# Mixture-of-experts layer with conditioned top-2 routing, shared expert, leaky ReLU gates

A Trainium2 kernel in raw Bass, and a series of changes to it. Each change is traced through the code, then its result is given.

The kernel computes router logits for eight token groups, picks two experts per token on the vector engine, and builds a slot map for the expert tiles on the tensor engine. Meanwhile three early groups pass through the shared expert in twelve steps, and nineteen weight chunks are staged and split into a high part (scalar engine) and low part (vector engine); all but the shared down chunk are squared and summed across partitions first, and scaled in the split. An expert loop over `TILES` slot tiles follows, then the remaining shared groups with the combination of the gathered expert rows. Buffers are reused heavily: the eight PSUM banks carry several names each, and `wexp` holds routing scratch and staging areas before the last experts' weights. Every engine queue is written by hand, and counted semaphores such as `hi_ok`, `lo_ok`, `h_ok` and `p_ok` order them.

## The inputs

The reference program's inputs, by name, type and shape:

~~~text
x: float32 [8, 512, 512]
cond_64: float32 [8, 64]
L0_cond_wt: float32 [8, 512]
L0_cond_wg: float32 [8, 64]
L0_cond_w_gate: float32 [8, 512, 256]
L0_cond_w_up: float32 [8, 512, 256]
L0_cond_w_down: float32 [8, 256, 512]
L0_cond_sw_gate: float32 [512, 512]
L0_cond_sw_up: float32 [512, 512]
L0_cond_sw_down: float32 [512, 512]
~~~

## The kernel

This version passes the check below. Parts that the changes do not touch are left out, as marked.

~~~python
import concourse.bass as bass
from concourse import mybir
from contextlib import ExitStack
P = 128
T, H, NE, M, SM, G = 4096, 512, 8, 256, 512, 64
KH = H // P
KM = M // P
KS = SM // P
TOPK = 2
GT = 512
NG = T // GT
TPG = GT // P
NC = T // P
EARLY = 3
U = 4
TILES = -(-(T * TOPK // P + NE - 1) // U) * U
SLOPE = 0.01
SG, SU, SD, FIRST_E = 0, 1, 2, 3
CHUNKS = FIRST_E + 2 * NE
GU_PART = KH * 2 * M
DN_PART = KM * H
E_SIZE = 2 * (GU_PART + DN_PART)
STEP_CHUNKS = [[], [2], [3], [4], [5], [], [], [6], [10], [11, 12], [13, 14], [15, 16]]
DOWN_CHUNKS = [[], [7, 8, 9], [17, 18]]
LOADS = [[5, 6, 7, 8], [9, 10, 11, 12, 13], [14, 15, 16, 17, 18]]
ROOM_OF = {5: 2, 6: 3, 7: 4, 8: 5, 9: 6, 10: 7, 11: 8, 12: 9, 13: 10, 15: 11, 16: 13, 17: 12, 18: 15}
HOTS_STEP = 4
POOL_LEAKY = 2 * KS
C_ID, C_TRI, C_IOTA, C_REV, C_SCAN, C_TOK, C_W = 0, 128, 256, 384, 392, 648, 680
def moe_kernel(nc, x, xT, wtT, wgT, condT, w_gate, w_up, w_down, sw_gate, sw_up, sw_down, consts, out):
    F32, F32R, F16, BF16, I32 = (mybir.dt.float32, mybir.dt.float32r, mybir.dt.float16, mybir.dt.bfloat16,
                                 mybir.dt.int32)
    ALU, ACT, AX = mybir.AluOpType, mybir.ActivationFunctionType, mybir.AxisListType
    xT_v = xT.rearrange("(k p) t -> p k t", p=P)
    wtT_v = wtT.rearrange("(k p) e -> p k e", p=P)
    ctx = ExitStack()
    with ctx:
        def sb(name, shape, dt=F32):
            return ctx.enter_context(nc.sbuf_tensor(name, shape, dt))
        def under(name, shape, dt):
            with nc.sbuf_tensor(name, shape, dt) as t:
                return t
        def sem(name):
            return ctx.enter_context(nc.semaphore(name))
        def sems(name, n):
            return [sem(f"{name}{i}") for i in range(n)]
        WIDE = EARLY
        X_TURN = 1
        assert U == KH
        YW = 2 * TPG
        YB = 4
        slot_rows = nc.dram_tensor("slot_rows", (TILES * P, H), F32, kind="Internal").ap()
# ... lines 53 to 57 left out
        def gu_part(e, part):
            at = e * E_SIZE + part * GU_PART
            return wexp16[:, at:at + GU_PART]
        def dn_part(e, part):
            at = e * E_SIZE + 2 * GU_PART + part * DN_PART
            return wexp16[:, at:at + DN_PART]
# ... lines 64 to 92 left out
        X = CHUNKS
# ... lines 94 to 107 left out
        xhl_late = htx[:, 0:2048].bitcast(F16).rearrange("p (s k t) -> p s k t", s=2, k=KH)
        xa_late = htx[:, 2048:4096].rearrange("p (k t) -> p k t", k=KH)
        area1 = sb("area1", [P, 2048])
        area2 = sb("area2", [P, 2048])
        xg = area1[:, :].rearrange("p (b h) -> p b h", b=U)
        z = area1[:, :].rearrange("p (b h) -> p b h", b=TPG)
        ysb = area2[:, :].rearrange("p (b h) -> p b h", b=U)
        yg = wexp[:, 4096:4096 + YB * TOPK * H].rearrange("p (b k h) -> p b k h", b=YB, k=TOPK)
        def flat(v):
            return v.rearrange("p c h -> p (c h)")
        def stage(n):
            if n < 2:
                return flat(acc[:, n * TPG:(n + 1) * TPG, :])
            if n == 14:
                return hot_t[:, 2 * E_SIZE // 2 - DN_PART:2 * E_SIZE // 2]
            if n == 15:
                return area1[:, :]
            if n == 16:
                return hot_t[:, 3 * E_SIZE // 2 - DN_PART:3 * E_SIZE // 2]
            if n == 17:
                return area2[:, :]
            if n == 18:
                return area1[:, 1024:2048]
            return (area1[:, :], area2[:, :], hot_t[:, 3 * E_SIZE // 2 - 2048:3 * E_SIZE // 2])[(n - 2) % 3]
        def x_router(g):
            at = 5 * E_SIZE // 2 + (g - 4) * KH * GT
            return (flat(xa), xb[:, :], htx[:, 0:2048], htx[:, 2048:4096])[g] if g < 4 else wexp[:, at:at + KH * GT]
        def squared(n):
            return [q for q in ((n + 1, n + 2) if n == SD else (n + 2,)) if q < CHUNKS]
        def early(g):
            return isinstance(g, int) and g < EARLY
        scr = wexp[:, 4 * E_SIZE // 2:5 * E_SIZE // 2]
        hot_t = wexp[:, 5 * E_SIZE // 2:]
# ... lines 141 to 145 left out
        def s3(i):
            return scr[:, i * 256:(i + 1) * 256].rearrange("p (c e) -> p c e", e=NE)
        logit, prob, keep, eq = s3(0), s3(1), s3(2), s3(3)
        hot1, hot2, rank, tmp = s3(4), s3(5), s3(6), s3(7)
        cnt_ec = scr[:, 2048:2304].rearrange("p (e c) -> p e c", e=NE)
        cum_ec = scr[:, 2304:2560].rearrange("p (e c) -> p e c", e=NE)
        small = scr[:, 2560:2880].rearrange("p (n c) -> p n c", n=10)
        etmp = scr[:, 2880:2920].rearrange("p (n e) -> p n e", n=5)
        eint = scr[:, 2920:2928].bitcast(I32)
        row_i = scr[:, 2944:3072].bitcast(I32).rearrange("p (n c) -> p n c", n=2 * TOPK)
        member = sb("member", [P, NC, NE], BF16)
        tile_cmp = sb("tile_cmp", [P, TILES, NE])
        bank = [ctx.enter_context(nc.psum_tensor(f"bank{i}", [P, 512], F32)) for i in range(8)]
        ps_g, ps_u, ps_p = bank[0:2], bank[2:4], bank[4:8]
        ps_x, ps_gu, ps_h, ps_y = bank[0:2], bank[2:4], bank[4:6], bank[6:8]
        ps_lt, ps_bias, ps_log, ps_rank, ps_cnt, ps_map = bank[6:8], bank[4], bank[5], bank[4], bank[6], bank[1]
        wt_in, cst_in = sem("wt_in"), sem("cst_in")
        xt_in = sems("xt_in", NG)
        xa_in = sem("xa_in")
        ch_in = sems("ch_in", 4)
        x_in = sem("x_in")
        cast = sem("cast")
        bias_mm, bias_ok = sem("bias_mm"), sem("bias_ok")
        lt_mm, lt_ok, log_tr = sem("lt_mm"), sem("lt_ok"), sem("log_tr")
        r_step = sem("r_step")
        exp_in, exp_ok = sem("exp_in"), sem("exp_ok")
        member_ok, rank_mm, tokens_ok, route_ok = sem("member_ok"), sem("rank_mm"), sem("tokens_ok"), sem("route_ok")
        counts_ok, rows_ok, hots_ok, map_mm, map_ok = sem("counts_ok"), sem("rows_ok"), sem("hots_ok"), sem("map_mm"), sem("map_ok")
        xsq_act, xsq_dve, xsum_ok, xall_ok, xscale_ok = sem("xsq_act"), sem("xsq_dve"), sem("xsum_ok"), sem("xall_ok"), sem("xscale_ok")
        sq_ok, all_ok, scale_ok, hi_ok, lo_ok = sem("sq_ok"), sem("all_ok"), sem("scale_ok"), sem("hi_ok"), sem("lo_ok")
        xhi_ok, xlo_ok = sem("xhi_ok"), sem("xlo_ok")
        gu_mm, gs_ok, slope_ok, lg_ok, h_ok, hhi_ok, hlo_ok = (sem("gu_mm"), sem("gs_ok"), sem("slope_ok"), sem("lg_ok"), sem("h_ok"),
                                                     sem("hhi_ok"), sem("hlo_ok"))
        p_mm, p_ok = sem("p_mm"), sem("p_ok")
        eidx_ok, xg_in = sem("eidx_ok"), sems("xg_in", U)
        ex_tr, exhi_ok, exlo_ok, eg_mm, eg_ok, elg_ok, eh_ok = (sem("ex_tr"), sem("exhi_ok"), sem("exlo_ok"), sem("eg_mm"),
# ... lines 182 to 203 left out
        def chunk_arrived(n):
            return 16 * sum(len(chunk_loads(i)) for i in range(n % 4, n + 1, 4))
# ... lines 206 to 216 left out
        def _(sp):
            def load_chunk(n):
                if n == 4:
                    sp.wait_ge(lt_mm, NG)
                    sp.wait_ge(xsq_act, NG // 2)
                    sp.wait_ge(xsq_dve, NG // 2)
                if n == 14:
                    sp.wait_ge(map_mm, 1)
                if n in ROOM_OF:
                    sp.wait_ge(hi_ok, ROOM_OF[n] + 1)
                    sp.wait_ge(lo_ok, ROOM_OF[n] + 1)
                for dst, src in chunk_loads(n):
                    sp.dma_start(dst, src).then_inc(ch_in[n % 4], 16)
            sp.dma_start(wt_sb[:, :, :], wtT_v).then_inc(wt_in, 16)
            for j, g in enumerate(order):
                sp.dma_start(x_router(g).rearrange("p (k t) -> p k t", k=KH), xT_v[:, :, g * GT:(g + 1) * GT]
                             ).then_inc(xt_in[g], 16)
                if j == 0:
                    sp.dma_start(wg_sb[:, :], wgT).then_inc(cst_in, 16)
                    sp.dma_start(cond_sb[:, :], condT).then_inc(cst_in, 16)
                    sp.dma_start(cst[:, :], consts).then_inc(cst_in, 16)
                if j == 1:
                    load_chunk(SG)
                if j == 3:
                    load_chunk(SU)
            load_chunk(SD)
            load_chunk(FIRST_E)
            load_chunk(FIRST_E + 1)
            sp.wait_ge(lo_ok, 2)
            sp.wait_ge(hi_ok, 2)
            for g in range(EARLY):
                if g < EARLY - 1:
                    sp.dma_start(acc[:, g * TPG:(g + 1) * TPG, :],
                                 x[g * GT:(g + 1) * GT, :].rearrange("(c p) h -> p c h", p=P)).then_inc(x_in, 16)
                sp.wait_ge(xhi_ok, g * KH + KH)
                sp.wait_ge(xlo_ok, g * KH + KH)
                if g < EARLY - 1:
                    sp.dma_start(xa, xT_v[:, :, (g + 1) * GT:(g + 2) * GT]).then_inc(xa_in, 16)
                else:
                    sp.dma_start(xa, x[g * GT:(g + 1) * GT, :].rearrange("(c p) h -> p c h", p=P)).then_inc(x_in, 16)
                for n in LOADS[g]:
                    load_chunk(n)
            sp.wait_ge(p_mm, EARLY * TPG)
            sp.dma_start(xa_late, xT_v[:, :, EARLY * GT:(EARLY + 1) * GT]).then_inc(xa_in, 16)
            with sp.Fori(0, TILES // U) as j:
                for b in range(U):
                    sp.wait_ge(ey_ok, j * U + (b + 1))
                    sp.dma_start(slot_rows[bass.ds((j * U + b) * P, P), :], ysb[:, b, :]).then_inc(y_out[b], 16)
            def late(g, first=False, last=False, first_old=None, q0=None):
                for t in range(TPG):
                    if not first:
                        sp.wait_ge(z_out[t], g * 16 - 16 * EARLY)
                    sp.dma_start(z[:, t, :], x[bass.ds((g * TPG + t) * P, P), :]).then_inc(z_in[t], 16)
                if not last:
                    sp.wait_ge(xhi_ok, g * KH + KH)
                    sp.wait_ge(xlo_ok, g * KH + KH)
                    sp.dma_start(xa_late, xT_v[:, :, bass.ds(g * GT + GT, GT)]).then_inc(xa_in, 16)
                if first_old is not None:
                    for o in range(TPG):
# ... lines 276 to 278 left out
                for t in range(TPG):
                    sp.wait_ge(p_ok, g * TPG + (t + 1))
                    sp.dma_start(out[bass.ds((g * TPG + t) * P, P), :], z[:, t, :]).then_inc(z_out[t], 16)
            sp.wait_ge(ex_tr, TILES)
# ... lines 283 to 291 left out
        def _(pool):
            def times_token(k):
                pool.wait_ge(hots_ok, k + 1)
                nc.gpsimd.tensor_tensor(hot_v[k], hot_v[k], cst[:, C_TOK:C_TOK + NC].unsqueeze(2)
                                        .to_broadcast([P, NC, TILES]), ALU.mult).then_inc(tokens_ok, 1)
            def all_sum(n):
                pool.wait_ge(sq_ok, n + 1)
                nc.gpsimd.partition_all_reduce(sq_all[:, n:n + 1], squares[:, n:n + 1], P, bass.bass_isa.ReduceOp.add).then_inc(all_ok, 1)
# ... lines 300 to 303 left out
            def sums(n):
                for q in squared(n):
                    pool.wait_ge(sq_ok, q)
                    nc.gpsimd.partition_all_reduce(sq_all[:, q:q + 1], squares[:, q:q + 1], P,
                                                   bass.bass_isa.ReduceOp.add).then_inc(all_ok, 1)
            for g in range(EARLY):
                for m in range(KS):
# ... lines 311 to 317 left out
                    nc.gpsimd.tensor_tensor(ht_early[:, 1, m, :], gs[:, m % 2, :], ht_early[:, 0, m, :], ALU.subtract
                                            ).then_inc(hlo_ok, 1)
                    for n in STEP_CHUNKS[s]:
                        sums(n)
                for n in DOWN_CHUNKS[g]:
                    sums(n)
            def index_x(i, b):
                nc.gpsimd.tensor_copy(idx_e[:, b:b + 1], slot_tok[:, bass.ds(i, 1)]).then_inc(eidx_ok, 1)
            def gather_x(b):
                nc.gpsimd.indirect_dma_start(out=xg[:, b, :], out_offset=None, in_=x,
                                             in_offset=bass.IndirectOffsetOnAxis(ap=idx_e[:, b:b + 1], axis=0)
                                             ).then_inc(xg_in[b], 16)
            def turn_x(j, b):
                i = j * U + b
                pool.wait_ge(ex_tr, i - (U - 2))
                pool.wait_ge(eidx_ok, i + 1)
                index_x(i + 1, (b + 1) % U)
                gather_x(b)
# ... lines 336 to 355 left out
            def index_y(c, b):
                nc.gpsimd.tensor_copy(idx_c[:, b, :], pos[:, :, bass.ds(c, 1)].rearrange("p k o -> p (k o)")).then_inc(cidx_ok, 1)
            def gather_y(n, b):
                for k in range(TOPK):
                    nc.gpsimd.indirect_dma_start(out=yg[:, b, k, :], out_offset=None, in_=slot_rows,
                                                 in_offset=bass.IndirectOffsetOnAxis(ap=idx_c[:, n:n + 1, k:k + 1]
                                                                                     .rearrange("p n k -> p (n k)"), axis=0)
                                                 ).then_inc(yg_in[b], 16)
            def turn_y(q, n, c_next):
                if not isinstance(q, int) or q >= YB:
                    pool.wait_ge(comb_ok, q - (YB - 1))
                pool.wait_ge(cidx_ok, q + 1)
                index_y(c_next, (n + 1) % YW)
                gather_y(n, n % YB)
            def wide_order(g, old):
                return [c for t in range(TPG) for c in (g * TPG + t, old + t)] + [g * TPG + TPG]
# ... lines 372 to 388 left out
        def _(act):
            A, C = nc.scalar.activation, ACT.Copy
            def square(n):
                act.wait_ge(ch_in[n % 4], chunk_arrived(n))
                v, high, _ = chunk_parts(n)
                A(high.bitcast(BF16), v, ACT.Square, accum_out=squares[:, n:n + 1]).then_inc(sq_ok, 1)
            def high(n):
                v, hi, _ = chunk_parts(n)
                if n == SD:
                    act.wait_ge(ch_in[n % 4], chunk_arrived(n))
                    A(hi, v, C).then_inc(hi_ok, 1)
                else:
                    act.wait_ge(scale_ok, n + 1 - (n > SD))
                    A(hi, v, C, scale=scale[:, n:n + 1]).then_inc(hi_ok, 1)
            def squares_behind(n):
                for q in squared(n):
                    if q == FIRST_E + 8:
                        act.wait_ge(route_ok, 1)
                    if q == FIRST_E + 10:
                        act.wait_ge(map_mm, 1)
                    if q in (16, 18):
                        act.wait_ge(lo_ok, q - 1)
                    square(q)
            for j in range(1, NG, 2):
                act.wait_ge(xt_in[order[j]], 16)
                if j > 1:
                    act.wait_ge(xsq_act, j // 2)
                A(dump[0], x_router(order[j]), ACT.Square, accum_out=x_squares[:, j:j + 1]).then_inc(xsq_act, 1)
                if j == 1:
                    act.wait_ge(cst_in, 48)
# ... lines 419 to 426 left out
            def x_high(g):
                src, dst = (xa, xhl_early) if early(g) else (xa_late, xhl_late)
                if isinstance(g, int) and g == 0:
                    act.wait_ge(xscale_ok, 1)
                    act.wait_ge(lt_mm, order.index(1) + 1)
                else:
                    act.wait_ge(xa_in, g * 16)
                    act.wait_ge(gu_mm, g * KS)
                for k in range(KH):
                    A(dst[:, 0, k, :], src[:, k, :], C, scale=scale[:, X:X + 1]).then_inc(xhi_ok, 1)
            def shared_gate(s, b, first=False):
                act.wait_ge(gu_mm, s + 1)
                if not first:
                    act.wait_ge(hlo_ok, s - 1)
                pool_leaky = isinstance(s, int) and s < POOL_LEAKY
                A(gs[:, b, :], ps_g[b][:, :], ACT.Relu if pool_leaky else C, scale=inv_sh[:, 0:1]).then_inc(gs_ok, 1)
                if pool_leaky:
                    A(sloped[:, s % KS, :], ps_g[b][:, :], ACT.Relu, scale=inv_sh[:, 2:3]).then_inc(slope_ok, 1)
            def h_high(s, m, ht):
                act.wait_ge(h_ok, s + 1)
                A(ht[:, 0, m, :], gs[:, m % 2, :], C).then_inc(hhi_ok, 1)
# ... lines 448 to 464 left out
            def x_high_e(i, b):
                act.wait_ge(ex_tr, i + 1)
                A(xts[:, b, 0, :], ps_x[b][:, :], C, scale=scale[:, X:X + 1]).then_inc(exhi_ok, 1)
            def gate_out(i, b, first=False):
                act.wait_ge(eg_mm, i + 1)
                if not first:
                    act.wait_ge(hsq_ok, i - 1)
                A(ge[:, b, :], ps_gu[b][:, 0:M], C, scale=inv_gu[:, bass.ds(i, 1)]).then_inc(eg_ok, 1)
            def h_square(i, b, b4):
                act.wait_ge(eh_ok, i + 1)
                A(ge[:, b, :], he[:, b, :], ACT.Square, accum_out=h_sq[:, b4:b4 + 1]).then_inc(hsq_ok, 1)
            def h_high_e(i, b):
                act.wait_ge(eh_tr, i + 1)
                A(hts[:, b, 0, :], ps_h[b][:, 0:M], C).then_inc(ehhi_ok, 1)
            def y_rows(i, b, b4, stored):
                act.wait_ge(ey_mm, i + 1)
                if stored is not None:
                    act.wait_ge(y_out[b4], stored)
                A(ysb[:, b4, :], ps_y[b][:, :], C, scale=y_scale[:, b4:b4 + 1]).then_inc(ey_ok, 1)
            def turn(j, last=False):
                static = isinstance(j, int)
                for b in range(U):
# ... lines 487 to 523 left out
        def _(dve):
            step = [0]
            def then(ins):
                step[0] += 1
                ins.then_inc(r_step, 1)
                dve.wait_ge(r_step, step[0])
            def bc(v):
                return v.unsqueeze(2).to_broadcast([P, NC, NE])
            V = nc.vector
            TWO23 = float(1 << 23)
            def power(sq, ex, sc, iv):
                then(V.tensor_scalar(ex, sq.bitcast(I32), 24, None, ALU.logical_shift_right))
                V.tensor_scalar(sc.bitcast(I32), ex, -TWO23, 204 * TWO23, ALU.mult, ALU.add)
                return V.tensor_scalar(iv.bitcast(I32), ex, TWO23, 50 * TWO23, ALU.mult, ALU.add)
            def chunk_scale(n):
                dve.wait_ge(all_ok, n + 1 - (n > SD))
                c = slice(n, n + 1)
                power(sq_all[:, c], half_exp[:, c], scale[:, c], inv[:, c]).then_inc(scale_ok, 1)
            def chunk_low(n):
                v, hi, lo = chunk_parts(n)
                dve.wait_ge(hi_ok, n + 1)
                if n == SD:
                    V.tensor_tensor(lo, v, hi, ALU.subtract).then_inc(lo_ok, 1)
                else:
                    V.scalar_tensor_tensor(lo, v, scale[:, n:n + 1], hi, ALU.mult, ALU.subtract).then_inc(lo_ok, 1)
            def x_scale():
                dve.wait_ge(xsq_act, NG // 2)
                dve.wait_ge(xsq_dve, NG // 2)
                V.tensor_reduce(squares[:, X:X + 1], x_squares[:, :], AX.X, ALU.add).then_inc(xsum_ok, 1)
                dve.wait_ge(xall_ok, 1)
                then(power(sq_all[:, X:X + 1], half_exp[:, X:X + 1], scale[:, X:X + 1], inv[:, X:X + 1]))
                then(V.tensor_scalar(inv_sh[:, 0:2], inv[:, SG:SU + 1], inv[:, X:X + 1], None, ALU.mult))
                V.tensor_scalar(inv_sh[:, 2:3], inv_sh[:, 0:1], -SLOPE, None, ALU.mult).then_inc(xscale_ok, 1)
            for j, g in enumerate(order):
                if j % 2 == 0:
                    dve.wait_ge(xt_in[g], 16)
                    if j:
                        dve.wait_ge(xsq_dve, j // 2)
                    V.scalar_tensor_tensor(dump[1], x_router(g), 1.0, x_router(g), ALU.mult, ALU.mult,
                                           accum_out=x_squares[:, j:j + 1]).then_inc(xsq_dve, 1)
                if j == 0:
                    dve.wait_ge(bias_mm, 1)
                    V.tensor_copy(bias_sb[:, :], ps_bias[0:NE, 0:NG]).then_inc(bias_ok, 1)
                    dve.wait_ge(bias_ok, 1)
                if j == NG - 1:
                    x_scale()
                dve.wait_ge(lt_mm, j + 1)
                if j >= 2:
                    dve.wait_ge(log_tr, j - 1)
                V.tensor_scalar(lt[:, j % 2, :], ps_lt[j % 2][0:NE, :], bias_sb[:, g:g + 1], 0.5,
                                ALU.add, ALU.mult).then_inc(lt_ok, 1)
                if j == 1:
# ... lines 576 to 581 left out
            def x_low(g):
                src, dst = (xa, xhl_early) if early(g) else (xa_late, xhl_late)
                for k in range(KH):
                    dve.wait_ge(xhi_ok, g * KH + (k + 1))
                    V.scalar_tensor_tensor(dst[:, 1, k, :], src[:, k, :], scale[:, X:X + 1], dst[:, 0, k, :],
                                           ALU.mult, ALU.subtract).then_inc(xlo_ok, 1)
# ... lines 588 to 602 left out
            then(V.tensor_tensor(hot1, rev, bc(r1), ALU.is_equal))
            def second_choice():
                then(V.scalar_tensor_tensor(keep, hot1, -2.0, prob, ALU.mult, ALU.add))
                then(V.tensor_reduce(m2, keep, AX.X, ALU.max))
                then(V.tensor_tensor(eq, keep, bc(m2), ALU.is_equal))
                then(V.tensor_tensor(eq, eq, rev, ALU.mult))
                then(V.tensor_reduce(r2, eq, AX.X, ALU.max))
                then(V.tensor_tensor(hot2, rev, bc(r2), ALU.is_equal))
                V.tensor_tensor(member[:, :, :], hot1, hot2, ALU.add).then_inc(member_ok, 1)
            end = etmp[:, 2]
            def weights():
                then(V.tensor_tensor(wsum, m1, m2, ALU.add))
                then(V.tensor_scalar(wsum, wsum, 1e-20, None, ALU.add))
                then(V.reciprocal(wsum, wsum))
                V.tensor_tensor(wts[:, 0, :], m1, wsum, ALU.mult)
                V.tensor_tensor(wts[:, 1, :], m2, wsum, ALU.mult)
            def counts():
                dve.wait_ge(rank_mm, 1)
                V.tensor_copy(rank, ps_rank[:, 0:NC * NE].rearrange("p (c e) -> p c e", e=NE))
                V.tensor_copy(cnt_ec, ps_cnt[:, 0:NC * NE].rearrange("p (c e) -> p e c", e=NE)).then_inc(counts_ok, 1)
                dve.wait_ge(counts_ok, 1)
            def positions():
                cnt_f = cnt_ec.rearrange("p e c -> p (e c)")
                cum_f = cum_ec.rearrange("p e c -> p (e c)")
                then(V.tensor_tensor_scan(cum_f, cst[:, C_SCAN:C_SCAN + NE * NC], cnt_f, 0.0, ALU.mult, ALU.add))
                then(V.tensor_tensor(cnt_ec, cum_ec, cnt_ec, ALU.subtract))
                then(V.tensor_tensor(rank, rank, cnt_ec.rearrange("p e c -> p c e"), ALU.add))
# ... lines 630 to 640 left out
            def slots():
# ... lines 642 to 653 left out
                V.tensor_copy(tile_exp[:, :], tile_f[0:1, :]).then_inc(route_ok, 1)
            def tile_hots():
                tb = [P, TILES, NE]
                then(V.tensor_tensor(tile_cmp[:, :, :], cst[:, C_IOTA:C_IOTA + NE].unsqueeze(1).to_broadcast(tb),
                                     tile_f[:, :].unsqueeze(2).to_broadcast(tb), ALU.is_equal))
            def tile_scales():
                tb = [P, TILES, NE]
                prod = gs_t[:, 0:TILES * NE].rearrange("p (t e) -> p t e", e=NE)
                dve.wait_ge(hlo_ok, EARLY * KS)
                igu = inv[:, FIRST_E:CHUNKS:2]
                idn = inv[:, FIRST_E + 1:CHUNKS:2]
                for src, dst in ((igu, inv_gu), (idn, inv_dn)):
                    then(V.tensor_tensor(prod, tile_cmp[:, :, :], src.unsqueeze(1).to_broadcast(tb), ALU.mult))
                    then(V.tensor_reduce(dst[:, :], prod, AX.X, ALU.add))
                V.tensor_scalar(inv_gu[:, :], inv_gu[:, :], inv[:, X:X + 1], None, ALU.mult).then_inc(tiles_ok, 1)
                dve.wait_ge(tiles_ok, 1)
            def hot_tiles(k):
                V.tensor_tensor(hot_v[k], cst[:, C_IOTA:C_IOTA + TILES].unsqueeze(1).to_broadcast([P, NC, TILES]),
                                row_f[:, TOPK + k].unsqueeze(2).to_broadcast([P, NC, TILES]), ALU.is_equal
                                ).then_inc(hots_ok, 1)
            def hot_rows(k):
                V.tensor_tensor(hot_row[:, k], cst[:, C_IOTA:C_IOTA + P].unsqueeze(1).to_broadcast([P, NC, P]),
                                row_f[:, k].unsqueeze(2).to_broadcast([P, NC, P]), ALU.is_equal).then_inc(rows_ok, 1)
            def shared_h(s, m, ht, chunks=()):
                b = m % 2
                g = gs[:, b, :]
                if not (isinstance(s, int) and s < POOL_LEAKY):
                    dve.wait_ge(gs_ok, s + 1)
                    V.scalar_tensor_tensor(g, g, SLOPE, g, ALU.mult, ALU.max).then_inc(lg_ok, 1)
                dve.wait_ge(lg_ok, s + 1)
                V.scalar_tensor_tensor(g, ps_u[b][:, :], inv_sh[:, 1:2], g, ALU.mult, ALU.mult).then_inc(h_ok, 1)
                for n in chunks:
                    chunk_low(n)
                if ht is ht_late:
                    dve.wait_ge(hhi_ok, s + 1)
                    V.tensor_tensor(ht[:, 1, m, :], g, ht[:, 0, m, :], ALU.subtract).then_inc(hlo_ok, 1)
            def add_p(rows, g, t):
                dve.wait_ge(p_mm, g * TPG + (t + 1))
                V.tensor_tensor(rows, ps_p[t][:, :], rows, ALU.add).then_inc(p_ok, 1)
            def scales(chunks):
                for n in chunks:
                    if n != SD:
                        chunk_scale(n)
            def adds(g):
                dve.wait_ge(x_in, 16 * (g + 1))
                for t in range(TPG):
                    add_p(acc[:, g * TPG + t, :], g, t)
            behind = {0: [second_choice], 1: [weights], 2: [counts], 5: [lambda: hot_rows(0)], 6: [lambda: hot_rows(1)],
                      7: [lambda: adds(0)], 2 * KS: [lambda: adds(1), tile_hots]}
            for g in range(EARLY):
                for m in range(KS):
                    s = g * KS + m
                    if s == 2 * KS:
                        dve.wait_ge(map_mm, 1)
                        V.tensor_scalar(slot_tok[:, :], ps_map[:, 0:TILES], float(T // 2), None, ALU.add).then_inc(map_ok, 1)
                    scales(STEP_CHUNKS[s])
                    shared_h(s, m, ht_early, STEP_CHUNKS[s])
                    for part in behind.get(s, ()):
                        part()
                if g + 1 < EARLY:
                    x_low(g + 1)
                if g == 0:
                    positions()
                    tiles_of_experts()
                    slots()
                    hot_tiles(0)
                    hot_tiles(1)
                chunks = DOWN_CHUNKS[g]
                scales(chunks[:1])
                for i, n in enumerate(chunks):
# ... lines 724 to 726 left out
                    chunk_low(n)
            def expert_h(i, b, b4, first, last=False):
                g, h = ge[:, b, :], he[:, b, :]
                dve.wait_ge(eg_ok, i + 1)
                V.scalar_tensor_tensor(g, g, SLOPE, g, ALU.mult, ALU.max).then_inc(elg_ok, 1)
                dve.wait_ge(elg_ok, i + 1)
                if not first:
# ... lines 734 to 739 left out
                dve.wait_ge(hsq_ok, i + 1)
                V.tensor_scalar(h_exp[:, c], h_sq[:, c].bitcast(I32), 24, None, ALU.logical_shift_right).then_inc(hexp_ok, 1)
                dve.wait_ge(hexp_ok, i + 1)
                V.tensor_scalar(h_scale[:, c].bitcast(I32), h_exp[:, c], -TWO23, 204 * TWO23, ALU.mult, ALU.add
# ... lines 744 to 746 left out
                dve.wait_ge(hscale_ok, i + 1)
                V.tensor_scalar(h, h, h_scale[:, c], None, ALU.mult).then_inc(hs_ok, 1)
                dve.wait_ge(hinv_ok, i + 1)
                V.tensor_tensor(y_scale[:, c], h_inv[:, c], inv_dn[:, bass.ds(i, 1)], ALU.mult).then_inc(yscale_ok, 1)
            def x_low_e(i, b):
                dve.wait_ge(exhi_ok, i + 1)
                V.scalar_tensor_tensor(xts[:, b, 1, :], ps_x[b][:, :], scale[:, X:X + 1], xts[:, b, 0, :],
                                       ALU.mult, ALU.subtract).then_inc(exlo_ok, 1)
            def h_low_e(i, b):
                dve.wait_ge(ehhi_ok, i + 1)
                V.tensor_tensor(hts[:, b, 1, :], ps_h[b][:, 0:M], hts[:, b, 0, :], ALU.subtract).then_inc(ehlo_ok, 1)
# ... lines 758 to 760 left out
            for i in range(U * (X_TURN + 1)):
# ... lines 762 to 767 left out
                if i >= U * X_TURN:
                    dve.wait_ge(xhi_ok, EARLY * KH + b + 1)
                    V.scalar_tensor_tensor(xhl_late[:, 1, b, :], xa_late[:, b, :], scale[:, X:X + 1], xhl_late[:, 0, b, :],
                                           ALU.mult, ALU.subtract).then_inc(xlo_ok, 1)
# ... lines 772 to 782 left out
            def combine(rows, c, q, b, turns):
                dve.wait_ge(yg_in[b], turns * 32)
                V.scalar_tensor_tensor(rows, yg[:, b, 0, :], wts[:, 0, bass.ds(c, 1)], rows, ALU.mult, ALU.add
                                       ).then_inc(half_ok, 1)
                dve.wait_ge(half_ok, q + 1)
                return V.scalar_tensor_tensor(rows, yg[:, b, 1, :], wts[:, 1, bass.ds(c, 1)], rows, ALU.mult, ALU.add
                                              ).then_inc(comb_ok, 1)
            def late(g, q0, first_old=None):
                per = 2 if first_old is not None else 1
                n = 0
# ... lines 793 to 816 left out
        def _(pe):
            mm = nc.tensor.matmul
            ident = cst[:, C_ID:C_ID + P]
            PASSES = ((0, 0), (0, 1), (1, 0))
            pe.wait_ge(wt_in, 16)
            def logits_tr(j):
                pe.wait_ge(lt_ok, j + 1)
                for t in range(TPG):
                    c = order[j] * TPG + t
                    last = nc.tensor.transpose(ps_log[:, c * NE:(c + 1) * NE], lt[:, j % 2, t * P:(t + 1) * P],
                                               ident[0:NE, 0:NE])
                last.then_inc(log_tr, 1)
            for j, g in enumerate(order):
                pe.wait_ge(xt_in[g], 16)
                if j >= 2:
                    pe.wait_ge(lt_ok, j - 1)
                for k in range(KH):
                    last = mm(ps_lt[j % 2][0:NE, :], wt_sb[:, k, :], x_router(g)[:, k * GT:(k + 1) * GT],
                              start=k == 0, stop=k == KH - 1)
                last.then_inc(lt_mm, 1)
                if j == 0:
                    pe.wait_ge(cst_in, 48)
                    mm(ps_bias[0:NE, 0:NG], wg_sb[:, :], cond_sb[:, :], start=True, stop=True).then_inc(bias_mm, 1)
                if j >= 1:
                    logits_tr(j - 1)
            logits_tr(NG - 1)
            def gate_up(s, m, g, first=False):
                b = m % 2
                xhl = xhl_early if early(g) else xhl_late
                if not first:
                    pe.wait_ge(h_ok, s - 1)
                for which, ps in ((0, ps_g), (1, ps_u)):
                    n = 0
                    for k in range(KH):
                        if m == 0 and which == 0:
                            pe.wait_ge(xlo_ok, g * KH + (k + 1))
                        for wp, xp in PASSES:
                            last = mm(ps[b][:, :], swgu[:, which, wp, k, m * P:(m + 1) * P], xhl[:, xp, k, :],
                                      start=n == 0, stop=n == 3 * KH - 1)
                            n += 1
                last.then_inc(gu_mm, 1)
            def down(g, blocks):
                ht = ht_early if early(g) else ht_late
                for t in range(TPG):
                    if blocks[0] == 0 and not (early(g) and g == 0):
                        pe.wait_ge(p_ok, g * TPG + (t + 1 - TPG))
                    for m in blocks:
                        for n, (hp, wp) in enumerate(PASSES):
                            last = mm(ps_p[t][:, :], ht[:, hp, m, t * P:(t + 1) * P], swd[:, wp, m, :],
                                      start=m == 0 and n == 0, stop=m == KS - 1 and n == 2)
                    if blocks[-1] == KS - 1:
                        last.then_inc(p_mm, 1)
            def downs(g, between=None):
                pe.wait_ge(hlo_ok, g * KS + KS - 1)
                down(g, range(KS - 1))
                if between is not None:
                    between()
                pe.wait_ge(hlo_ok, g * KS + KS)
                down(g, [KS - 1])
            def slot_map():
                pe.wait_ge(rows_ok, TOPK)
                pe.wait_ge(tokens_ok, TOPK)
                pe.wait_ge(h_ok, 2 * KS)
                n = 0
                for k in range(TOPK):
                    for c in range(NC):
                        last = mm(ps_map[:, 0:TILES], hot_row[:, k, c, :], hot_v[k][:, c, :],
                                  start=n == 0, stop=n == TOPK * NC - 1)
                        n += 1
                last.then_inc(map_mm, 1)
            pe.wait_ge(lo_ok, 2)
            for g in range(EARLY):
                for m in range(KS):
                    s = g * KS + m
                    if s == 2 * KS + 1:
                        pe.wait_ge(map_ok, 1)
                    gate_up(s, m, g, first=s < 2)
                    if s == 2:
                        pe.wait_ge(cast, 1)
                        pe.wait_ge(member_ok, 1)
                        mem = member[:, :, :].rearrange("p c e -> p (c e)")
                        mm(ps_rank[:, 0:NC * NE], tri[:, :], mem, start=True, stop=True)
                        mm(ps_cnt[:, 0:NC * NE], ones[:, :], mem, start=True, stop=True).then_inc(rank_mm, 1)
                if g == 0:
                    pe.wait_ge(counts_ok, 1)
                    pe.wait_ge(lo_ok, SD + 1)
                downs(g, between=slot_map if g == 1 else None)
            def x_tr(i, b, b4, turn):
                pe.wait_ge(xg_in[b4], turn)
                for k in range(KH):
                    last = nc.tensor.transpose(ps_x[b][:, k * P:(k + 1) * P], xg[:, b4, k * P:(k + 1) * P], ident)
                last.then_inc(ex_tr, 1)
            def expert_gate_up(i, b, first, e):
                pe.wait_ge(exlo_ok, i + 1)
                if not first:
                    pe.wait_ge(eh_ok, i - 1)
                n = 0
                for wp in range(2):
                    for k in range(KH):
                        w = wexp16[:, bass.ds(e * E_SIZE + (wp * GU_PART + k * 2 * M), 2 * M)]
                        for xp in range(2 - wp):
                            last = mm(ps_gu[b][:, :], xts[:, b, xp, k * P:(k + 1) * P], w, start=n == 0, stop=n == 3 * KH - 1)
                            n += 1
                last.then_inc(eg_mm, 1)
            def h_tr(i, b):
                pe.wait_ge(hs_ok, i + 1)
                for m in range(KM):
                    last = nc.tensor.transpose(ps_h[b][:, m * P:(m + 1) * P], he[:, b, m * P:(m + 1) * P], ident)
                last.then_inc(eh_tr, 1)
            def expert_down(i, b, first, e):
                pe.wait_ge(ehlo_ok, i + 1)
# ... lines 928 to 931 left out
                for wp in range(2):
                    for m in range(KM):
                        w = wexp16[:, bass.ds(e * E_SIZE + (2 * GU_PART + wp * DN_PART + m * H), H)]
                        for hp in range(2 - wp):
                            last = mm(ps_y[b][:, :], hts[:, b, hp, m * P:(m + 1) * P], w, start=n == 0, stop=n == 3 * KM - 1)
                            n += 1
                last.then_inc(ey_mm, 1)
            def expert(i):
                return nc.tensor.value_load(tile_exp[0:1, bass.ds(i, 1)], min_val=0, max_val=NE - 1)
            pe.wait_ge(route_ok, 1)
            x_tr(0, 0, 0, 16)
            x_tr(1, 1, 1, 16)
            def turn(j, last=False):
                static = isinstance(j, int)
                for b in range(U):
# ... lines 947 to 952 left out
                    if static and i == 1:
                        pe.wait_ge(p_ok, EARLY * TPG)
                    if not (static and i < 1):
                        h_tr(i - 1, (b - 1) % 2)
                    if not (static and i < 2):
                        expert_down(i - 2, b % 2, static and i < 4, expert(i - 2))
            turn(0)
            with pe.Fori(1, TILES // U - 1) as j:
                turn(j)
            turn(TILES // U - 1, last=True)
            pe.wait_ge(eh_ok, TILES - 1)
            gate_up(EARLY * KS, 0, EARLY)
            h_tr(TILES - 1, 1)
            for i in (TILES - 2, TILES - 1):
                expert_down(i, i % 2, False, expert(i))
            pe.wait_ge(eh_ok, TILES)
            for m in range(1, KS):
                gate_up(EARLY * KS + m, m, EARLY)
            pe.wait_ge(ey_ok, TILES)
            downs(EARLY)
            with pe.Fori(EARLY + 1, NG) as g:
                for m in range(KS):
                    gate_up(g * KS + m, m, g)
                downs(g)
def kernel(**inputs):
    import numpy as np
    import concourse.bacc as bacc
    from concourse.bass_utils import run_bass_kernel_spmd
    def lay(a):
        return np.ascontiguousarray(a)
    pre = "L0_cond_"
    x = lay(inputs["x"]).reshape(T, H)
    p = np.arange(P)
    c = np.zeros((P, C_W), np.float32)
    c[:, C_ID:C_ID + P] = np.eye(P)
    c[:, C_TRI:C_TRI + P] = p[:, None] < p[None, :]
    c[:, C_IOTA:C_IOTA + P] = p[None, :]
    c[:, C_REV:C_REV + NE] = NE - np.arange(NE)
    c[:, C_SCAN:C_SCAN + NE * NC] = np.arange(NE * NC) % NC != 0
    c[:, C_TOK:C_TOK + NC] = P * np.arange(NC)[None, :] + p[:, None] - T // 2
    arrays = {
        "x": x, "xT": lay(x.T), "wtT": lay(np.asarray(inputs[pre + "wt"]).T), "wgT": lay(np.asarray(inputs[pre + "wg"]).T),
        "condT": lay(np.asarray(inputs["cond_64"]).T),
        "w_gate": lay(inputs[pre + "w_gate"]), "w_up": lay(inputs[pre + "w_up"]), "w_down": lay(inputs[pre + "w_down"]),
        "sw_gate": lay(inputs[pre + "sw_gate"]), "sw_up": lay(inputs[pre + "sw_up"]), "sw_down": lay(inputs[pre + "sw_down"]),
        "consts": c,
    }
    nc = bacc.Bacc("TRN2", target_bir_lowering=False, num_devices=1)
    arrays = {f"in_{n}": a for n, a in arrays.items()}
    args = [nc.dram_tensor(n, a.shape, mybir.dt.from_np(a.dtype), kind="ExternalInput").ap() for n, a in arrays.items()]
    args.append(nc.dram_tensor("out_dram", (T, H), mybir.dt.float32, kind="ExternalOutput").ap())
    moe_kernel(nc, *args)
    r = run_bass_kernel_spmd(nc, [arrays], core_ids=[0])
    return r.results[0]["out_dram"].reshape(NG, GT, H)
~~~

## The check

Each version is built for the chip and then run in the instruction-level simulator with its race detector on. The run must end, and the outputs must be finite and agree with the reference within bounds. A version can fail by a data race (a PSUM bank conflict among them), a semaphore race, a deadlock, NaN or inf, wrong values, a read of memory that it has not written, or a refusal by the build. The simulator fills memory that was never written with NaN and refuses most reads of bytes that still belong to an earlier tile.

## Change 1, to the kernel above

~~~diff
--- before.py
+++ after.py
@@ -120,8 +120,6 @@
                 return flat(acc[:, n * TPG:(n + 1) * TPG, :])
             if n == 14:
                 return hot_t[:, 2 * E_SIZE // 2 - DN_PART:2 * E_SIZE // 2]
-            if n == 15:
-                return area1[:, :]
             if n == 16:
                 return hot_t[:, 3 * E_SIZE // 2 - DN_PART:3 * E_SIZE // 2]
             if n == 17:
~~~

The change removes the `n == 15` case from `stage`, so that chunk 15 takes its staging buffer from the general rule indexed by `(n - 2) % 3`. Two things are to be checked: whether `ROOM_OF[15]` holds chunk 15's load until its new buffer's previous chunk is converted, and whether `ROOM_OF[17]` holds chunk 17's load into `area2` until every earlier chunk staged there is converted.

`(15 - 2) % 3` is 1, so `stage(15)` becomes `area2[:, :]`, where the same rule puts chunks 3, 6, 9 and 12. Converting chunk n brings `hi_ok` and `lo_ok` to n + 1. `ROOM_OF[15]` is 11, so `load_chunk(15)` waits for 12, which stands for chunk 11 in `area1`; chunk 12 gives 13. The load just ahead, chunk 14, waits for `map_mm`, which the vector queue has already awaited before step 8.

`STEP_CHUNKS[9]` is `[11, 12]`. There `chunk_low(11)` brings `lo_ok` to 12 and the sync queue may start chunk 15's DMA into `area2`, while `chunk_low(12)` still has to read chunk 12 from the same buffer. No semaphore separates that read from the write.

`ROOM_OF[17]` is 12, so chunk 17's load waits for 13, and chunk 16's load ahead of it for 14. Chunk 15 in `area2` is converted only at 16, which is a second fault. `LOADS[2]` lists 15 before 17, so chunk 15's load meets its race first.

Verdict: it fails with a data race.

Result: the version failed with a data race.

~~~text
RaceCondition: Single-core race (core 0)
WRITE(area2) without proper synchronization with prior op READ(area2) which is DVE instruction #155, but this WRITE is only synchronized with DVE instructions through #154. The current op is SDMA packets on HWDGE queue of SP (qSPDynamicHW) engines 0,1,2,3,4,5,6,7,8,9,10,11,12,13,14,15 (#38 on engine 0).
Prior Instruction I-1674 : DVE TensorScalarPtr wait:S[hi_ok]>=13 out=[dt.float16@wexp_set+29696:[[49152, 128], [1, 1024]]] in=[dt.float32@area2_set:[[2048, 128], [1, 1024]], dt.float32@scale_set+12:[[20, 128], [1, 1]], dt.float16@wexp_set+28672:[[49152, 128], [1, 1024]]] op0=AluOpType.mult reverse0=False op1=AluOpType.subtract reverse1=False apply_transpose=False is_tensor_scalar_addr=False is_scalar_tensor_tensor=True is_tensor_tensor_scan=False negate_second_output=False  update:S[lo_ok]++1
[cut]
~~~

## Change 2, to the kernel above

~~~diff
--- before.py
+++ after.py
@@ -158,10 +158,11 @@
         bank = [ctx.enter_context(nc.psum_tensor(f"bank{i}", [P, 512], F32)) for i in range(8)]
         ps_g, ps_u, ps_p = bank[0:2], bank[2:4], bank[4:8]
         ps_x, ps_gu, ps_h, ps_y = bank[0:2], bank[2:4], bank[4:6], bank[6:8]
-        ps_lt, ps_bias, ps_log, ps_rank, ps_cnt, ps_map = bank[6:8], bank[4], bank[5], bank[4], bank[6], bank[1]
+        ps_lt, ps_bias, ps_log, ps_rank, ps_cnt, ps_map = bank[6:8], bank[4], bank[5], bank[7], bank[6], bank[1]
         wt_in, cst_in = sem("wt_in"), sem("cst_in")
         xt_in = sems("xt_in", NG)
         xa_in = sem("xa_in")
+        x1_in = sems("x1_in", KH)
         ch_in = sems("ch_in", 4)
         x_in = sem("x_in")
         cast = sem("cast")
~~~

The change moves `ps_rank` from `bank[4]` to `bank[7]` and declares `KH` semaphores `x1_in` that nothing yet uses. Two things are to be checked: whether every read of `ps_lt[1]` in `bank[7]` is finished before the rank matmul writes there, and whether `counts` has copied `ps_rank` before `down` first writes `ps_p[3]`.

`ps_lt` is `bank[6:8]`, so odd `j` of the router loop fill `bank[7]`, the last at `j = 7`. The vector `tensor_scalar` that reads `ps_lt[j % 2]` raises `lt_ok`, to 8 at `j = 7`. On the tensor queue `logits_tr(NG - 1)` waits for `lt_ok` 8, and the rank matmul is issued later on that queue, at `s == 2`. Every read of `ps_lt[1]` has ended by then, and its accumulation group is closed. The rank matmul opens its own with `start=True` over 256 fp32 columns, half the bank; `ps_cnt` keeps `bank[6]`.

`ps_p[3]` is `bank[7]`. `counts` copies `ps_rank` first and `ps_cnt` second, and the second copy raises `counts_ok`. The Trainium skill's page "PSUM — Partial Sum Buffer" calls the VectorE queue strict FIFO, so the increment comes from the later of the two reads. At `g == 0` the tensor queue passes `pe.wait_ge(counts_ok, 1)` ahead of `downs`, so all four `ps_p` banks, `bank[7]` included, are first written as `ps_p` after both copies.

Verdict: it passes the check.

Result: the version passed the check.

## Change 3, on top of change 2

~~~diff
--- before.py
+++ after.py
@@ -20,8 +20,8 @@
 GU_PART = KH * 2 * M
 DN_PART = KM * H
 E_SIZE = 2 * (GU_PART + DN_PART)
-STEP_CHUNKS = [[], [2], [3], [4], [5], [], [], [6], [10], [11, 12], [13, 14], [15, 16]]
-DOWN_CHUNKS = [[], [7, 8, 9], [17, 18]]
+STEP_CHUNKS = [[], [2], [3], [4], [5], [], [6], [7, 8], [11], [12, 13], [14, 15], [16]]
+DOWN_CHUNKS = [[], [9, 10], [17, 18]]
 LOADS = [[5, 6, 7, 8], [9, 10, 11, 12, 13], [14, 15, 16, 17, 18]]
 ROOM_OF = {5: 2, 6: 3, 7: 4, 8: 5, 9: 6, 10: 7, 11: 8, 12: 9, 13: 10, 15: 11, 16: 13, 17: 12, 18: 15}
 HOTS_STEP = 4
@@ -230,8 +230,12 @@
                     sp.dma_start(dst, src).then_inc(ch_in[n % 4], 16)
             sp.dma_start(wt_sb[:, :, :], wtT_v).then_inc(wt_in, 16)
             for j, g in enumerate(order):
-                sp.dma_start(x_router(g).rearrange("p (k t) -> p k t", k=KH), xT_v[:, :, g * GT:(g + 1) * GT]
-                             ).then_inc(xt_in[g], 16)
+                if j == 0:
+                    for k in range(KH):
+                        sp.dma_start(x_router(g)[:, k * GT:(k + 1) * GT], xT_v[:, k, g * GT:(g + 1) * GT]).then_inc(x1_in[k], 16)
+                else:
+                    sp.dma_start(x_router(g).rearrange("p (k t) -> p k t", k=KH), xT_v[:, :, g * GT:(g + 1) * GT]
+                                 ).then_inc(xt_in[g], 16)
                 if j == 0:
                     sp.dma_start(wg_sb[:, :], wgT).then_inc(cst_in, 16)
                     sp.dma_start(cond_sb[:, :], condT).then_inc(cst_in, 16)
@@ -557,9 +561,12 @@
                 V.tensor_scalar(inv_sh[:, 2:3], inv_sh[:, 0:1], -SLOPE, None, ALU.mult).then_inc(xscale_ok, 1)
             for j, g in enumerate(order):
                 if j % 2 == 0:
-                    dve.wait_ge(xt_in[g], 16)
                     if j:
+                        dve.wait_ge(xt_in[g], 16)
                         dve.wait_ge(xsq_dve, j // 2)
+                    else:
+                        for k in range(KH):
+                            dve.wait_ge(x1_in[k], 16)
                     V.scalar_tensor_tensor(dump[1], x_router(g), 1.0, x_router(g), ALU.mult, ALU.mult,
                                            accum_out=x_squares[:, j:j + 1]).then_inc(xsq_dve, 1)
                 if j == 0:
@@ -699,14 +706,16 @@
                 dve.wait_ge(x_in, 16 * (g + 1))
                 for t in range(TPG):
                     add_p(acc[:, g * TPG + t, :], g, t)
-            behind = {0: [second_choice], 1: [weights], 2: [counts], 5: [lambda: hot_rows(0)], 6: [lambda: hot_rows(1)],
-                      7: [lambda: adds(0)], 2 * KS: [lambda: adds(1), tile_hots]}
+            behind = {0: [second_choice], 1: [weights], 5: [lambda: adds(0), lambda: hot_rows(0)], 6: [lambda: hot_rows(1)],
+                      2 * KS: [lambda: adds(1), tile_hots]}
             for g in range(EARLY):
                 for m in range(KS):
                     s = g * KS + m
                     if s == 2 * KS:
                         dve.wait_ge(map_mm, 1)
                         V.tensor_scalar(slot_tok[:, :], ps_map[:, 0:TILES], float(T // 2), None, ALU.add).then_inc(map_ok, 1)
+                    if s == 2:
+                        counts()
                     scales(STEP_CHUNKS[s])
                     shared_h(s, m, ht_early, STEP_CHUNKS[s])
                     for part in behind.get(s, ()):
@@ -828,10 +837,13 @@
                                                ident[0:NE, 0:NE])
                 last.then_inc(log_tr, 1)
             for j, g in enumerate(order):
-                pe.wait_ge(xt_in[g], 16)
+                if j:
+                    pe.wait_ge(xt_in[g], 16)
                 if j >= 2:
                     pe.wait_ge(lt_ok, j - 1)
                 for k in range(KH):
+                    if j == 0:
+                        pe.wait_ge(x1_in[k], 16)
                     last = mm(ps_lt[j % 2][0:NE, :], wt_sb[:, k, :], x_router(g)[:, k * GT:(k + 1) * GT],
                               start=k == 0, stop=k == KH - 1)
                 last.then_inc(lt_mm, 1)
@@ -856,24 +868,22 @@
                                       start=n == 0, stop=n == 3 * KH - 1)
                             n += 1
                 last.then_inc(gu_mm, 1)
-            def down(g, blocks):
+            def down(g, ahead_of_last=None):
                 ht = ht_early if early(g) else ht_late
-                for t in range(TPG):
-                    if blocks[0] == 0 and not (early(g) and g == 0):
-                        pe.wait_ge(p_ok, g * TPG + (t + 1 - TPG))
-                    for m in blocks:
+                for m in range(KS):
+                    if m == KS - 1 and ahead_of_last is not None:
+                        ahead_of_last()
+                    pe.wait_ge(hlo_ok, g * KS + (m + 1))
+                    for t in range(TPG):
+                        if m == 0 and not (early(g) and g == 0):
+                            pe.wait_ge(p_ok, g * TPG + (t + 1 - TPG))
+                        if m == 0 and t == 2 and early(g) and g == 0:
+                            pe.wait_ge(counts_ok, 1)
                         for n, (hp, wp) in enumerate(PASSES):
                             last = mm(ps_p[t][:, :], ht[:, hp, m, t * P:(t + 1) * P], swd[:, wp, m, :],
                                       start=m == 0 and n == 0, stop=m == KS - 1 and n == 2)
-                    if blocks[-1] == KS - 1:
-                        last.then_inc(p_mm, 1)
-            def downs(g, between=None):
-                pe.wait_ge(hlo_ok, g * KS + KS - 1)
-                down(g, range(KS - 1))
-                if between is not None:
-                    between()
-                pe.wait_ge(hlo_ok, g * KS + KS)
-                down(g, [KS - 1])
+                        if m == KS - 1:
+                            last.then_inc(p_mm, 1)
             def slot_map():
                 pe.wait_ge(rows_ok, TOPK)
                 pe.wait_ge(tokens_ok, TOPK)
@@ -899,9 +909,8 @@
                         mm(ps_rank[:, 0:NC * NE], tri[:, :], mem, start=True, stop=True)
                         mm(ps_cnt[:, 0:NC * NE], ones[:, :], mem, start=True, stop=True).then_inc(rank_mm, 1)
                 if g == 0:
-                    pe.wait_ge(counts_ok, 1)
                     pe.wait_ge(lo_ok, SD + 1)
-                downs(g, between=slot_map if g == 1 else None)
+                down(g, slot_map if g == 1 else None)
             def x_tr(i, b, b4, turn):
                 pe.wait_ge(xg_in[b4], turn)
                 for k in range(KH):
@@ -970,11 +979,11 @@
             for m in range(1, KS):
                 gate_up(EARLY * KS + m, m, EARLY)
             pe.wait_ge(ey_ok, TILES)
-            downs(EARLY)
+            down(EARLY)
             with pe.Fori(EARLY + 1, NG) as g:
                 for m in range(KS):
                     gate_up(g * KS + m, m, g)
-                downs(g)
+                down(g)
 def kernel(**inputs):
     import numpy as np
     import concourse.bacc as bacc
~~~

The change reschedules weight chunks, splits the first `xT` load over `x1_in`, moves `counts` and `adds(0)` earlier, and makes `down` loop over `m` outside `t`. Two things are to be checked: whether `down` writes no `ps_p` bank before `counts` has read `ps_rank` and `ps_cnt`, and whether each chunk's load, square and sum can complete before its new step without a circular wait.

`ps_p[2]` and `ps_p[3]` are `bank[6]` and `bank[7]`, which hold `ps_cnt` and, since the version it starts from, `ps_rank`; `ps_p[0]` and `ps_p[1]` hold neither. With `m` outside, bank 6 is first touched at `m == 0`, `t == 2`, right after `pe.wait_ge(counts_ok, 1)`, and bank 7 at `t == 3`. `counts()` now runs once, ahead of `shared_h(2)`. Its `rank_mm` follows `gate_up(2)`, which needs `h_ok` 1, and `member_ok` from step 0, so no circle closes. `adds(0)` in step 5 needs `p_mm` 4, and `gate_up(5)` stands behind `down(0)`.

`sums(n)` reduces chunk n + 2, or 3 and 4 at `SD`. Each chunk now stands in a later phase than the one two before it: 6 in step 6 and 8 in step 7, then 9 and 10 after it, 11 in step 8, 13 in step 9. `ROOM_OF` names a chunk at least three back, and chunk 14 waits for `map_mm`, complete before step 8. The first `xT` pieces bring each `x1_in[k]` to 16, where both consumers wait.

Verdict: it passes the check.

Result: the version passed the check.
